# A change to a kernel

A Trainium2 kernel in raw Bass. Each change is traced through the code before it is run; then its result is given, and at the end why.

## The inputs

The reference program's inputs, by name, type and shape:

~~~text
x: float32 [8, 512, 32, 32]
L0_conv_in_w: float32 [512, 512]
L0_conv_in_b: float32 [512]
L0_conv_c1_w: float32 [256, 256]
L0_conv_c1_b: float32 [256]
L0_conv_c2_w: float32 [256, 256, 2, 2]
L0_conv_c2_b: float32 [256]
L0_conv_c3_w: float32 [256, 256, 2, 2]
L0_conv_c3_b: float32 [256]
L0_conv_out_w: float32 [512, 256]
L0_conv_out_b: float32 [512]
L0_conv_xw1: float32 [40, 256]
L0_conv_dtw1: float32 [256, 8]
L0_conv_dtb1: float32 [256]
L0_conv_Al1: float32 [256, 16]
L0_conv_Dv1: float32 [256]
L0_conv_g1: float32 [256]
L0_conv_be1: float32 [256]
L0_conv_xw2: float32 [40, 256]
L0_conv_dtw2: float32 [256, 8]
L0_conv_dtb2: float32 [256]
L0_conv_Al2: float32 [256, 16]
L0_conv_Dv2: float32 [256]
L0_conv_g2: float32 [256]
L0_conv_be2: float32 [256]
L0_conv_xw3: float32 [40, 256]
L0_conv_dtw3: float32 [256, 8]
L0_conv_dtb3: float32 [256]
L0_conv_Al3: float32 [256, 16]
L0_conv_Dv3: float32 [256]
L0_conv_g3: float32 [256]
L0_conv_be3: float32 [256]
L1_conv_qkv_w: float32 [1536, 512]
L1_conv_h_pos: float32 [32, 1, 512]
L1_conv_w_pos: float32 [1, 32, 512]
L2_conv_dw_w: float32 [512, 1, 3, 3]
L2_conv_dw_b: float32 [512]
L2_conv_ln_g: float32 [512]
L2_conv_ln_b: float32 [512]
L2_conv_off_w: float32 [512, 288]
L2_conv_off_b: float32 [288]
L2_conv_mask_w: float32 [512, 144]
L2_conv_mask_b: float32 [144]
L2_conv_in_w: float32 [512, 512]
L2_conv_in_b: float32 [512]
L2_conv_out_w: float32 [512, 512]
L2_conv_out_b: float32 [512]
~~~

## The kernel

This version passes the check below. Parts that the changes do not touch are left out, as marked.

~~~python
from contextlib import ExitStack
import numpy as np
import concourse.bass as bass
from concourse import mybir
ALU = mybir.AluOpType
ACT = mybir.ActivationFunctionType
AX = mybir.AxisListType
F32 = mybir.dt.float32
BF16 = mybir.dt.bfloat16
I32 = mybir.dt.int32
U32 = mybir.dt.uint32
FOREGROUND = [mybir.EngineType.PE, mybir.EngineType.Activation, mybir.EngineType.DVE, mybir.EngineType.SP]
P = 128
NB, C, H, W = 8, 512, 32, 32
N = H * W
CT = C // P
NH = N // 2
PT = N // P
EPS_GN, EPS_LN = 1e-5, 1e-5
DI, DT = 256, 2
NS, RDT = 16, 8
BC = 2 * NS
KX = BC + RDT
LEN = {1: N, 2: N // 4, 3: N // 16}
HEADS, HD = 8, C // 8
G, CG, KP = 16, C // 16, 9
TW = W + 1
PW = W + 2
NOFF, NMSK = G * KP * 2, G * KP
ITERS, EPS_T, EPS_D = 20, 1e-12, 1e-12
FACTOR = 0.15
def _log1p_coefficients():
    deg = 8
    e = (np.cos(np.pi * (np.arange(400) + 0.5) / 400) + 1) / 2
    fit = np.polynomial.chebyshev.Chebyshev.fit(e, np.log1p(e) / e, deg, domain=[0, 1])
    return [float(np.float32(c)) for c in fit.convert(kind=np.polynomial.Polynomial).coef]
LOG1P = _log1p_coefficients()
COLS = {}
def _columns():
    at = 0
    for name, n in [("in_b", 4), ("c1_b", 2), ("c2_b", 2), ("c3_b", 2), ("out_b", 4),
                    ("dtb1", 2), ("dtb2", 2), ("dtb3", 2), ("Al1", 32), ("Al2", 32), ("Al3", 32),
                    ("Dv1", 2), ("Dv2", 2), ("Dv3", 2), ("g1", 2), ("g2", 2), ("g3", 2),
                    ("be1", 2), ("be2", 2), ("be3", 2), ("h_pos", CT * H), ("w_pos", CT * W),
                    ("dw_w", CT * KP), ("dw_b", CT), ("ln_g", CT), ("ln_b", CT), ("out_b2", CT)]:
        COLS[name] = (at, n)
        at += n
    return at
NCOL = _columns()
class Order:
    def __init__(self, eng, sem):
        self.eng, self.sem, self.n = eng, sem, 0
    def mark(self, ins):
        ins.then_inc(self.sem, 1)
        self.n += 1
        return self.n
    def wait(self, n=None):
        self.eng.wait_ge(self.sem, self.n if n is None else n)
    def step(self, ins):
        self.mark(ins)
        self.wait()
class Gather:
    NG = 5
    def __init__(self, bd, image):
        self.bd, self.image, nc = bd, image, bd.nc
        self.sems = bd.gather_sems
        self.gathered = self.sems[0:self.NG]
        self.prod, self.summed, self.listed, self.granted, self.scaled = self.sems[self.NG:self.NG + 5]
        self.stored = self.sems[self.NG + 5:]
        self.units = PT * G
        self.begun = self.kept = self.issued = self.ticks = 0
        self.target = self.scaled_to = self.stage_first = self.shared = 0
        self.split = {}
    def plan(self, units, ticks=0, blocks=0):
        bd, nc, pool = self.bd, self.bd.nc, self.bd.nc.gpsimd
        self.scaled_to = self.stage_first = self.target
        self.target = min(self.units, self.target + units)
        if blocks:
            for n in range(self.scaled_to, self.target):
                self.shared += 1
                self.split[n] = (blocks, self.shared)
        rows = [(n, k) for n in range(self.issued, min(self.units, self.target + self.NG - 1)) for k in range(KP)]
        if not self.issued:
            pool.wait_ge(self.listed, 1)
        seen = 0
        for i, (n, k) in enumerate(rows):
            m, g = n // G, n % G
            if k == 0 and n:
                pool.wait_ge(self.gathered[(n - 1) % self.NG], 16 * KP * ((n - 1) // self.NG + 1))
            if k == 0 and n >= self.NG:
                pool.wait_ge(self.summed, n - self.NG + 1)
            if i * ticks // len(rows) > seen:
                seen = i * ticks // len(rows)
                pool.wait_ge(self.granted, self.ticks + seen)
            nc.gpsimd.indirect_dma_start(
                bd.gat[n % self.NG][:, k * 4 * CG:(k + 1) * 4 * CG], None, bd.rows,
                bass.IndirectOffsetOnAxis(ap=bd.idx[:, m, g * KP + k:g * KP + k + 1], axis=0))\
                .then_inc(self.gathered[n % self.NG], 16)
        self.issued += len(rows) // KP
        self.ticks += ticks
    def scale(self, act, done, of):
        bd, nc = self.bd, self.bd.nc
        weights = bd.wts[:].rearrange("p n k -> p (n k)")
        goal = self.stage_first + (self.target - self.stage_first) * done // of
        for n in range(self.scaled_to, goal):
            gat, (blocks, _) = bd.gat[n % self.NG], self.split[n]
            act.wait_ge(self.gathered[n % self.NG], 16 * KP * (n // self.NG + 1))
            for k in range(blocks):
                block, i = gat[:, k * CG:(k + 1) * CG], n * KP * 4 + k
                ins = nc.scalar.activation(block, block, ACT.Copy, scale=weights[:, i:i + 1])
            ins.then_inc(self.scaled, 1)
        self.scaled_to = max(goal, self.scaled_to)
    def weigh(self, dve):
        bd, nc, n = self.bd, self.bd.nc, self.begun
        m, g = n // G, n % G
        gat = bd.gat[n % self.NG]
        blocks, turn = self.split.get(n, (0, 0))
        dve.wait_ge(self.gathered[n % self.NG], 16 * KP * (n // self.NG + 1))
        v = gat[:].rearrange("p (k c) -> p k c", c=CG)[:, blocks:, :]
        wv = bd.wts[:].rearrange("p n (k a) -> p (n k) a", a=1)[:, n * KP * 4 + blocks:(n + 1) * KP * 4, :]\
            .to_broadcast([P, KP * 4 - blocks, CG])
        nc.vector.tensor_tensor(v, v, wv, ALU.mult).then_inc(self.prod, 1)
        if g == 0 and m >= 2:
            dve.wait_ge(self.stored[m % 2], 16 * (m // 2))
        dve.wait_ge(self.prod, n + 1)
        if blocks:
            dve.wait_ge(self.scaled, turn)
        nc.vector.tensor_reduce(bd.dcn[m % 2][:, g * CG:(g + 1) * CG],
                                gat[:].rearrange("p (k c) -> p c k", c=CG), AX.X, ALU.add).then_inc(self.summed, 1)
        self.begun += 1
    def rest(self, dve):
        while self.begun < self.target:
            self.weigh(dve)
    def keep(self, sp):
        while (self.kept + 1) * G <= self.target:
            m = self.kept
            sp.wait_ge(self.summed, G * (m + 1))
            dst = self.bd.io["sampled"][bass.ds(self.image, 1)].rearrange("a n c -> (a n) c")
            sp.dma_start(dst[m * P:(m + 1) * P, :], self.bd.dcn[m % 2][:])\
                .then_inc(self.stored[m % 2], 16)
            self.kept += 1
        if self.target == self.units:
            for i in range(2):
                sp.wait_ge(self.stored[i], 16 * (PT // 2))
    def close(self):
        nc = self.bd.nc
        nums = [s.num for s in self.sems]
        with nc.Block() as block:
            @block.gpsimd
            def _(pool):
                pool.dma_reset(range(min(nums), max(nums) + 1))
        self.bd.meet(self.sems)
class Stage:
    def __init__(self, nc):
        self.nc = nc
    def __enter__(self):
        return self
    def __exit__(self, kind, value, trace):
        if kind is None:
            self.nc.multi_engine_barrier(FOREGROUND)
        return False
    def tensor(self, program):
        program(self.nc.tensor)
    def vector(self, program):
        program(self.nc.vector)
    def scalar(self, program):
        program(self.nc.scalar)
    def sync(self, program):
        program(self.nc.sync)
class Spread:
    def __init__(self, bd, dve, steps):
        self.bg, self.dve, self.steps, self.at = bd.bg, dve, steps, 0
        self.first = self.bg.begun if self.bg else 0
    def __call__(self):
        if self.bg:
            self.at += 1
            goal = self.first + (self.bg.target - self.first) * self.at // self.steps
            while self.bg.begun < goal:
                self.bg.weigh(self.dve)
    def end(self):
        if self.bg:
            self.bg.rest(self.dve)
class ScanPass:
    def __init__(self, tag, fi, wi, dirs):
        self.tag, self.fi, self.wi, self.w, self.dirs = tag, fi, wi, wi - 1, dirs
        self.L = LEN[fi]
        self.hl = min(self.L, NH)
        self.halves = self.L // self.hl
        self.nn = N // self.L
        self.chunks = NS // self.nn
    def shaped(self, z):
        return z[:, 0:N].rearrange("p (n s) -> p n s", n=self.nn)
    def banked(self, z):
        return z[:, 0:self.L].rearrange("p (h f) -> p h f", h=self.halves)
    def ybank(self, d, h):
        return d if len(self.dirs) == 2 else h
    def inner(self, d):
        if self.nn == 1:
            return slice(0, self.L)
        return slice(1, self.L) if self.dirs[d] > 0 else slice(0, self.L - 1)
    def first(self, d):
        return slice(0, 1) if self.dirs[d] > 0 else slice(self.L - 1, self.L)
class Builder:
    def __init__(self, nc, io):
        self.nc, self.io = nc, io
        self.sems = []
        self.held = ExitStack()
        self.stage = 0
        names = [f"gathered{i}" for i in range(Gather.NG)] + ["gat_prod", "gat_summed", "gat_listed", "gat_granted", "gat_scaled", "dcn_stored0", "dcn_stored1"]
        self.gather_sems = [nc.alloc_semaphore(n) for n in names]
        self.bg = None
        self.share = WITHOUT
        self.table_zero = nc.alloc_semaphore("table_zero")
        self.fetched = [nc.alloc_semaphore(f"late_fetched{i}") for i in range(2)]
    def sem(self, name):
        s = self.held.enter_context(self.nc.semaphore(f"{name}_{self.stage}"))
        self.sems.append(s)
        return s
    def zero_tables(self, sp):
        zero, wide = self.gat[0], KP * 4 * CG
        flat = self.io["tables"].rearrange("s r f -> (s r f)").rearrange("(p n) -> p n", p=P)
        full = flat.shape[1] // wide
        src = zero[:].rearrange("p (a f) -> p a f", a=1).to_broadcast([P, full, wide])
        sp.dma_start(flat[:, 0:full * wide].rearrange("p (a f) -> p a f", f=wide), src).then_inc(self.table_zero, 16)
        left = flat.shape[1] - full * wide
        if left:
            sp.dma_start(flat[:, full * wide:], zero[:, 0:left]).then_inc(self.table_zero, 16)
    def end_stage(self):
        self.meet(self.sems)
        self.held.close()
        self.sems = []
        self.stage += 1
    def meet(self, sems):
        nums = [s.num for s in sems]
        kept = self.gather_sems if sems is not self.gather_sems else []
        assert not any(min(nums) <= s.num <= max(nums) for s in kept)
        engines = FOREGROUND if kept else list(self.nc.engines.keys())
        self.nc.multi_engine_barrier(engines, sems_to_clear=range(min(nums), max(nums) + 1))
    def sb(self, ctx, name, shape, dt=F32):
        return ctx.enter_context(self.nc.sbuf_tensor(f"{name}_{self.stage}", shape, dt))
    def tick(self, eng):
        if self.bg:
            eng.sem_inc(self.bg.granted, 1)
    def scale(self, act, done, of):
        if self.bg:
            self.bg.scale(act, done, of)
    def background(self, block, units, first=None, then=None, ticks=0, blocks=0):
        if not self.bg or not units:
            for fn in (first, then):
                if fn:
                    block.sync(fn)
            return
        self.bg.plan(units, ticks, blocks)
        @block.sync
        def _(sp):
            if first:
                first(sp)
            self.bg.keep(sp)
            if then:
                then(sp)
    def gather_only(self, units):
        with Stage(self.nc) as block:
            self.background(block, units)
            @block.vector
            def _(dve):
                self.bg.rest(dve)
    def col(self, name, i=0, n=1):
        at = COLS[name][0]
        return self.cols[:, at + i:at + i + n]
    def constants(self, ctx):
        nc, io = self.nc, self.io
        self.PS = ctx.enter_context(nc.psum_tensor("PS", [P, 8, 512], F32))
        self.cols = self.sb(ctx, "cols", [P, NCOL])
        self.ident = self.sb(ctx, "ident", [P, P])
        self.grp = self.sb(ctx, "grp", [P, P])
        self.ones = self.sb(ctx, "ones", [P, P])
        self.sel = self.sb(ctx, "sel", [3 * BC, BC])
        self.pick = self.sb(ctx, "pick", [3 * BC, BC], BF16)
        self.mean256 = self.sb(ctx, "mean256", [P, P])
        self.mean512 = self.sb(ctx, "mean512", [P, P])
        self.eps = self.sb(ctx, "eps", [P, 2])
        self.A = self.sb(ctx, "A", [P, 3, DT * NS])
        self.basepos = self.sb(ctx, "basepos", [P, PT, 2 * KP])
        self.goff = self.sb(ctx, "goff", [P, G * KP])
        self.slot = self.sb(ctx, "slot", [P, 1])
        self.idx = self.sb(ctx, "idx", [P, PT, NMSK], U32)
        self.wts = self.sb(ctx, "wts", [P, PT * NMSK, 4])
        self.gat = [self.sb(ctx, f"gat{i}", [P, KP * 4 * CG]) for i in range(Gather.NG)]
        self.dcn = [self.sb(ctx, f"dcn{i}", [P, C]) for i in range(2)]
        self.inb2 = self.sb(ctx, "inb2", [1, C])
# ... lines 291 to 295 left out
        with nc.Block() as block:
            @block.sync
            def _(sp):
                for dst, src in ((cols, io["cols"]), (self.ident, io["ident"]), (self.grp, io["grp"]),
                                 (self.basepos, io["basepos"]), (self.goff, io["goff"]),
                                 (self.sel, io["sel"])):
                    sp.dma_start(dst[:], src[:]).then_inc(loaded, 16)
                sp.dma_start(self.inb2[:], io["in_b2"][:]).then_inc(loaded, 16)
                sp.dma_start(self.omb[:, 0:NOFF], io["off_b"][:].to_broadcast([P, NOFF])).then_inc(loaded, 16)
                sp.dma_start(self.omb[:, NOFF:], io["mask_b"][:].to_broadcast([P, NMSK])).then_inc(loaded, 16)
                sp.wait_ge(made, 1)
            @block.vector
            def _(dve):
                nc.vector.memset(self.gat[0][:], 0.0).then_inc(made, 1)
                nc.vector.memset(self.slot[:], 0.0).then_inc(vorder, 1)
                nc.vector.memset(self.ones[:], 1.0).then_inc(vorder, 1)
                nc.vector.memset(self.mean256[:], 1.0 / DI).then_inc(vorder, 1)
                nc.vector.memset(self.mean512[:], 1.0 / C).then_inc(vorder, 1)
                nc.vector.memset(self.eps[:, 0:1], EPS_LN).then_inc(vorder, 1)
                nc.vector.memset(self.eps[:, 1:2], EPS_D).then_inc(vorder, 1)
                dve.wait_ge(loaded, 16 * 9)
                nc.vector.tensor_copy(self.pick[:], self.sel[:]).then_inc(vorder, 1)
                dve.wait_ge(vorder, 7)
            @block.scalar
            def _(act):
                act.wait_ge(loaded, 16 * 9)
                for i in (1, 2, 3):
                    nc.scalar.activation(self.A[:, i - 1, :], self.col(f"Al{i}", 0, DT * NS), ACT.Exp)\
                        .then_inc(a_made, 1)
                act.wait_ge(a_made, 3)
            @block.gpsimd
            def _(pool):
                pool.wait_ge(a_made, 3)
                nc.gpsimd.tensor_scalar(self.A[:], self.A[:], -1.0, 1.0, ALU.mult, ALU.mult).then_inc(a_signed, 1)
                pool.wait_ge(a_signed, 1)
    def group_norm(self, ctx, tag, XN, sync=None, first=None):
        nc, X, PS = self.nc, self.X, self.PS
# ... lines 333 to 372 left out
            def _(pe):
                pe.wait_ge(stats, 1)
                nc.tensor.matmul(PS[:, 0, 0:2 * CT], self.grp[:], ms[:].rearrange("p a t -> p (a t)"),
                                 start=True, stop=True).then_inc(summed, 1)
            @block.scalar
            def _(act):
                act.wait_ge(var_ready, 1)
                nc.scalar.activation(sc[:, 2, :], sc[:, 1, :], ACT.Sqrt, bias=self.eps[:, 0:1])\
                    .then_inc(sd_ready, 1)
# ... lines 382 to 414 left out
                def _(dve):
                    for t in range(DT):
                        nc.vector.tensor_tensor(acc[1][:, t, :], acc[1][:, t, :], gate[:, t, :], ALU.mult)\
                            .then_inc(gated, 1)
                    spread = Spread(self, dve, 2 * CT)
                    for g in range(2 * CT):
                        dve.wait_ge(proj, g + 1)
                        x = X[:, g // 2, (g % 2) * NH:(g % 2 + 1) * NH]
                        nc.vector.scalar_tensor_tensor(out=x, in0=PS[:, g, :], scalar=self.col("out_b", g // 2),
                                                       in1=x, op0=ALU.add, op1=ALU.add).then_inc(added, 1)
                        spread()
                    spread.end()
                @block.tensor
                def _(pe):
                    pe.wait_ge(gated, DT)
                    for g in range(2 * CT):
                        co, h = g // 2, g % 2
                        for k in range(DT):
                            mm = nc.tensor.matmul(PS[:, g, :], w_out[:, k, co * P:(co + 1) * P],
                                                  acc[1][:, k, h * NH:(h + 1) * NH],
                                                  start=(k == 0), stop=(k == DT - 1))
                        mm.then_inc(proj, 1)
    def l0_convs(self, ctx, b, gate, f, w_out, xw, dtw):
# ... lines 438 to 443 left out
        XN = self.sb(ctx, "XN0", [P, CT, N])
# ... lines 445 to 447 left out
        def loads(sp):
            sp.dma_start(w_in[:], io["in_w"][:]).then_inc(win_loaded, 16)
            for dst, name in ((w_c1, "c1_w"), (w_c2, "c2_w"), (w_c3, "c3_w"),
                              (w_out, "out_w"), (xw, "xw"), (dtw, "dtw")):
                sp.dma_start(dst[:], io[name][:]).then_inc(w_loaded, 16)
        def first_loads(sp):
            for t in range(CT):
                sp.dma_start(X[:, t, :], src[:, t, :]).then_inc(x_loaded, 16)
            loads(sp)
# ... lines 457 to 461 left out
        with Stage(nc) as block:
            self.background(block, self.share["conv"], ticks=16)
            @block.vector
            def _(dve):
                Spread(self, dve, 1).end()
# ... lines 467 to 493 left out
            def _(act):
                for n, (kind, co, h) in enumerate(groups):
                    act.wait_ge(conv_done, n + 1)
                    half = slice(h * NH, (h + 1) * NH)
                    if kind == "in" and co < DT:
                        dst, fn, bias = xin[:, co, half], ACT.Identity, self.col("in_b", co)
                    elif kind == "in":
# ... lines 501 to 509 left out
    def l0_steps(self, passes, xw, dtw, ebufs, rbufs, begin):
# ... lines 511 to 513 left out
        before = [sum(p.halves for p in passes[:i]) for i in range(len(passes) + 1)]
        with Stage(nc) as block:
# ... lines 516 to 518 left out
                def rows(i):
                    p = passes[i]
                    if i >= 2:
                        pe.wait_ge(xd_out, before[i - 1])
                        pe.wait_ge(left_out, before[i - 1])
                    for h in range(p.halves):
                        for k in range(DT):
                            mm = nc.tensor.matmul(PS[0:KX, 2 * (i % 2) + h, 0:p.hl], xw[:, p.w, k, :],
                                                  p.f[:, k, h * p.hl:(h + 1) * p.hl],
                                                  start=(k == 0), stop=(k == DT - 1))
                        mm.then_inc(xd_done, 1)
# ... lines 530 to 543 left out
                def copy(i):
                    p = passes[i]
                    for h in range(p.halves):
                        act.wait_ge(xd_done, before[i] + h + 1)
                        sl = slice(h * p.hl, (h + 1) * p.hl)
                        nc.scalar.activation(p.xd[0:RDT, sl], PS[BC:KX, 2 * (i % 2) + h, 0:p.hl], ACT.Copy)\
                            .then_inc(xd_out, 1)
                        nc.scalar.activation(p.bc[0:BC, sl], PS[0:BC, 2 * (i % 2) + h, 0:p.hl], ACT.Copy)\
                            .then_inc(lead_out, 1)
# ... lines 553 to 572 left out
            def _(dve):
                o = Order(dve, order_s)
                spread = Spread(self, dve, len(passes))
                for i, p in enumerate(passes):
# ... lines 577 to 584 left out
                    for t in range(DT):
                        dve.wait_ge(sp_in, 3 * (DT * i + t) + 3)
                        if i and not t:
                            dve.wait_ge(sp_out, DT * i)
                        o.mark(nc.vector.tensor_scalar(q[t], e[t], LOG1P[-1], None, ALU.mult))
# ... lines 590 to 611 left out
    def l0_recurrence(self, passes, dA, hs, hc):
# ... lines 613 to 624 left out
        with Stage(nc) as block:
            self.background(block, self.share["scan"], ticks=len(runs), blocks=20)
            @block.tensor
            def _(pe):
                def broadcast(k, which, bank, done):
                    n, p, t, c = tiles[k]
                    per = max(1, NH // p.L)
                    for i in range(2):
                        for j in range(per):
                            row = which * NS + c * p.nn + (i * per + j if p.nn > 1 else 0)
                            pos = slice(0, p.L) if p.nn > 1 else slice(i * NH, (i + 1) * NH)
                            mm = nc.tensor.matmul(PS[:, bank + i, j * p.hl:(j + 1) * p.hl],
                                                  self.pick[:, row:row + 1].to_broadcast([3 * BC, P]),
                                                  p.bc[:, pos], start=True, stop=True)
                    mm.then_inc(done, 1)
# ... lines 640 to 642 left out
                for u, (k, n, p, t, c, d) in enumerate(runs):
                    final = u + 1 == tile_runs[k]
                    if final and k + 2 < len(tiles):
                        pe.wait_ge(scanned, u + 1)
                        broadcast(k + 2, 0, 2 + 2 * (k % 2), b_done)
                    pe.wait_ge(hc_ready, u + 1)
                    if final and k + 1 < len(tiles):
                        broadcast(k + 1, 1, 6, c_done)
                    if c == 0 and n:
                        pe.wait_ge(y_kept, 2 * n)
                    src = p.shaped(hc[u % 2])
                    for j in range(p.nn):
                        for h in range(p.halves):
                            mm = nc.tensor.matmul(PS[:, p.ybank(d, h), 0:p.hl], self.ident[:],
                                                  src[:, j, h * p.hl:(h + 1) * p.hl],
                                                  start=(c == 0 and j == 0),
                                                  stop=(c == p.chunks - 1 and j == p.nn - 1))
                    mm.then_inc(y_done, 1)
            @block.scalar
            def _(act):
                for u, (k, n, p, t, c, d) in enumerate(runs):
                    if u >= 4:
                        act.wait_ge(scanned, u - 3)
                    z, inner = p.shaped(dA[u % 4]), p.inner(d)
                    if p.nn > 1 and u - pass_starts[p.tag] < 4:
                        nc.scalar.activation(z[:, :, p.first(d)],
                                             self.ones[:, 0:p.nn].rearrange("p (n a) -> p n a", a=1), ACT.Copy, scale=0.0)
# ... lines 670 to 679 left out
            def _(dve):
                spread = Spread(self, dve, len(runs))
                def weigh(k):
                    n, p, t, c = tiles[k]
                    dve.wait_ge(b_done, k + 1)
                    src = p.dx[:, t, :].rearrange("p (a s) -> p a s", a=1).to_broadcast([P, p.nn, p.L])
                    z = p.shaped(dB[k % 2])
                    nc.vector.tensor_tensor(z, z, src, ALU.mult).then_inc(weighed, 1)
                def multiply(u):
                    k = runs[u][0]
                    dve.wait_ge(scanned, u + 1)
                    dve.wait_ge(c_done, k + 1)
                    if u >= 2:
                        dve.wait_ge(y_done, u - 1)
                    nc.vector.tensor_tensor(hc[u % 2][:], hs[u % 2][:], Cb, ALU.mult).then_inc(hc_ready, 1)
                def keep(n):
                    p, t = parts[n]
                    dve.wait_ge(y_done, part_runs[n])
                    for d in range(len(p.dirs)):
                        for h in range(p.halves):
                            sl = slice(h * p.hl, (h + 1) * p.hl)
                            nc.vector.scalar_tensor_tensor(
                                out=p.y[d][:, t, sl], in0=p.f[:, t, sl], scalar=self.col(f"Dv{p.wi}", t),
                                in1=PS[:, p.ybank(d, h), 0:p.hl], op0=ALU.mult, op1=ALU.add)\
                                .then_inc(y_kept, 1)
                weigh(0)
                for u, (k, n, p, t, c, d) in enumerate(runs):
# ... lines 707 to 714 left out
                    if u:
                        multiply(u - 1)
                    if n and u == part_runs[n - 1] + 1:
                        keep(n - 1)
                    if d == 0 and k + 1 < len(tiles):
                        weigh(k + 1)
                    spread()
# ... lines 722 to 725 left out
    def l0_norms(self, ctx, passes, acc):
# ... lines 727 to 733 left out
        with Stage(nc) as block:
# ... lines 735 to 737 left out
                def mean(n):
                    p, d = items[n]
                    if n >= 2:
                        pe.wait_ge(cent, DT * (n - 1))
                    for h in range(p.halves):
                        for t in range(DT):
                            mm = nc.tensor.matmul(PS[:, 4 * (n % 2) + h, 0:p.hl], self.mean256[:],
                                                  p.y[d][:, t, h * p.hl:(h + 1) * p.hl],
                                                  start=(t == 0), stop=(t == DT - 1))
                    mm.then_inc(mean_done, 1)
# ... lines 748 to 762 left out
                def squares(n):
                    p, d = items[n]
                    if n >= 2:
                        act.wait_ge(var_done, n - 1)
                    for t in range(DT):
                        act.wait_ge(cent, DT * n + t + 1)
                        nc.scalar.activation(sqs[n % 2][t][:, 0:p.L], p.y[d][:, t, :], ACT.Square)\
                            .then_inc(sq_ready, 1)
# ... lines 771 to 784 left out
            def _(dve):
                o = Order(dve, order_s)
                spread = Spread(self, dve, count)
                def centre(n):
                    p, d = items[n]
                    dve.wait_ge(mean_done, n + 1)
                    for t in range(DT):
                        yt = p.banked(p.y[d][:, t, :])
                        nc.vector.tensor_tensor(yt, yt, PS[:, 4 * (n % 2):4 * (n % 2) + p.halves, 0:p.hl],
                                                ALU.subtract).then_inc(cent, 1)
                centre(0)
                for n, (p, d) in enumerate(items):
# ... lines 797 to 799 left out
                    a = acc[p.fi]
                    fresh = p.tag != "1b" and d == 0
                    for t in range(DT):
                        yt = p.y[d][:, t, :]
# ... lines 804 to 809 left out
                    if not fresh:
                        first = o.n - DT
                        for t in range(DT):
                            o.wait(first + t + 1)
                            o.mark(nc.vector.tensor_tensor(a[:, t, :], a[:, t, :], p.y[d][:, t, :], ALU.add))
                    if p.tag in ("2", "1b") and d == len(p.dirs) - 1:
                        o.wait()
                        side = {1: W, 2: W // 2}[p.fi]
# ... lines 818 to 827 left out
    def layer1(self):
        nc, io, PS, X = self.nc, self.io, self.PS, self.X
        with ExitStack() as ctx:
            XN = self.sb(ctx, "XN1", [P, CT, N])
# ... lines 832 to 835 left out
            ET = [[self.sb(ctx, f"ET{i}{r}", [P, PT, 2 * P]) for r in range(2)] for i in range(2)]
            E = [self.sb(ctx, f"E{i}", [P, N]) for i in range(4)]
# ... lines 838 to 848 left out
            def load(sp):
                sp.dma_start(wq[:], io["qkv_w"][:]).then_inc(w_loaded, 16)
# ... lines 851 to 853 left out
            def quarter_at(j):
                if j % 2 == 0 and j // PT + 1 < pairs:
                    return j // PT + 1, (j % PT) // 2
            def chunk_at(j):
                if j % 2 == 1 and j >= 3:
                    return (j - 3) // 2
            with Stage(nc) as block:
                self.background(block, self.share["attention"], ticks=PT + 2 * steps)
                @block.tensor
                def _(pe):
                    def quarter(hp, r):
                        if r == 0 and hp:
                            pe.wait_ge(k_out, 2 * hp)
                        elif r in (1, 2):
# ... lines 868 to 890 left out
                    def turn(i):
                        pe.wait_ge(e_ready, i + 1)
                        if i:
                            pe.wait_ge(t_out0, i)
                            pe.wait_ge(t_out1, i)
                        for m in range(PT):
                            mm = nc.tensor.transpose(PS[:, 4 + m // 4, (m % 4) * P:(m % 4 + 1) * P],
                                                     E[i % 4][:, m * P:(m + 1) * P], self.ident[:])
                        mm.then_inc(t_done, 1)
# ... lines 900 to 913 left out
                    def inverses(c):
                        pe.wait_ge(rden_ready, c + 1)
                        if c:
                            pe.wait_ge(o_out, c)
                        for a in range(2):
                            for r in range(2):
                                i = 4 * c + 2 * a + r
                                mm = nc.tensor.matmul(PS[HD * r:HD * (r + 1), 6, (2 + a) * P:(3 + a) * P],
                                                      rden[:, i:i + 1].to_broadcast([P, HD]), self.ident[:],
                                                      start=True, stop=True, skip_group_check=True)
                                if a == 1:
                                    mm.then_inc(r_done, 1)
# ... lines 926 to 947 left out
                def _(act):
                    def q_copy(hp, r):
                        act.wait_ge(p_done, 4 * hp + r + 1)
                        nc.scalar.activation(q[hp % 2][:, r * NH:(r + 1) * NH], PS[:, 7, :], ACT.Copy)\
                            .then_inc(q_out, 1)
                    def turn_copy(i):
                        c, r = i // 4, i % 2
                        act.wait_ge(t_done, i + 1)
                        if c >= 2:
                            act.wait_ge(o_done[r], c - 1)
                        nc.scalar.activation(ET[c % 2][r][:, PT // 2:, (i % 4 // 2) * P:(i % 4 // 2 + 1) * P],
                                             PS[:, 5, :].rearrange("p (m f) -> p m f", f=P), ACT.Copy)\
                            .then_inc(t_out1, 1)
                    def exponential(i):
                        act.wait_ge(max_ready, i + 1)
                        if i >= 4:
                            act.wait_ge(t_done, i - 3)
                        r = i % 2
                        nc.scalar.activation(E[i % 4][:].rearrange("p (h f) -> p h f", h=2),
                                             PS[:, 2 * r:2 * r + 2, :], ACT.Exp, bias=nmax[:, i:i + 1],
                                             accum_out=den[:, i:i + 1]).then_inc(e_ready, 1)
                        self.tick(act)
                    def inverse_copy(c):
                        act.wait_ge(r_done, 2 * (c + 1))
                        for r in range(2):
                            act.wait_ge(o_done[r], c + 1)
                        if c:
                            act.wait_ge(o_out, c)
                        nc.scalar.activation(rrow[:], PS[:, 6, 2 * P:4 * P], ACT.Copy).then_inc(r_out, 1)
# ... lines 977 to 983 left out
                    for j in range(steps + 2):
# ... lines 985 to 991 left out
                        if 1 <= j <= steps:
                            turn_copy(2 * j - 1)
                        if quarter_at(j) and quarter_at(j)[1] < 2:
                            q_copy(*quarter_at(j))
                @block.vector
                def _(dve):
# ... lines 998 to 1000 left out
                    def k_copy(hp, r):
                        dve.wait_ge(p_done, 4 * hp + r + 1)
                        half, rows = r - 2, H // 2
                        k3 = kk[hp % 2][:, half * NH:(half + 1) * NH].rearrange("p (h w) -> p h w", w=W)
                        hpos = self.col("h_pos", hp * H + half * rows, rows).rearrange("p (h a) -> p h a", a=1)\
                            .to_broadcast([P, rows, W])
                        wpos = self.col("w_pos", hp * W, W).rearrange("p (a w) -> p a w", a=1)\
                            .to_broadcast([P, rows, W])
                        o.step(nc.vector.tensor_tensor(k3, PS[:, 7, :].rearrange("p (h w) -> p h w", w=W),
                                                       hpos, ALU.add))
                        nc.vector.tensor_tensor(k3, k3, wpos, ALU.add).then_inc(k_out, 1)
                    def maximum(i):
                        r = i % 2
                        dve.wait_ge(s_done[r], i // 2 + 1)
                        nc.vector.tensor_reduce(nmax[:, i:i + 1], PS[:, 2 * r:2 * r + 2, :], AX.XY, ALU.max,
                                                negate=True).then_inc(max_ready, 1)
                    def turn_copy(i):
                        c, r = i // 4, i % 2
                        dve.wait_ge(t_done, i + 1)
                        if c >= 2:
                            dve.wait_ge(o_done[r], c - 1)
                        nc.vector.tensor_copy(ET[c % 2][r][:, 0:PT // 2, (i % 4 // 2) * P:(i % 4 // 2 + 1) * P],
                                              PS[:, 4, :].rearrange("p (m f) -> p m f", f=P)).then_inc(t_out0, 1)
                    def invert(c):
                        dve.wait_ge(e_ready, 4 * (c + 1))
                        nc.vector.reciprocal(rden[:, 4 * c:4 * c + 4], den[:, 4 * c:4 * c + 4]).then_inc(rden_ready, 1)
                    def output(c):
                        hp, at = c // (PT // 2), c % (PT // 2) * 2 * P
                        for r in range(2):
                            dve.wait_ge(o_done[r], c + 1)
                        dve.wait_ge(r_out, c + 1)
                        o.step(nc.vector.tensor_tensor(ov[:], PS[:, 6, 0:2 * P], rrow[:], ALU.mult))
                        x = X[:, hp, at:at + 2 * P]
                        nc.vector.tensor_tensor(x, x, ov[:], ALU.add).then_inc(o_out, 1)
# ... lines 1035 to 1038 left out
                    for j in range(steps + 3):
                        if 1 <= j <= steps:
                            turn_copy(2 * j - 2)
                        if j < steps:
                            maximum(2 * j)
                            maximum(2 * j + 1)
                        if j >= 2 and j % 2 == 0 and j // 2 - 1 < chunks:
                            invert(j // 2 - 1)
                        if 1 <= j <= steps:
                            turn_copy(2 * j - 1)
                        if j and chunk_at(j - 1) is not None:
                            output(chunk_at(j - 1))
                        if quarter_at(j) and quarter_at(j)[1] >= 2:
                            k_copy(*quarter_at(j))
                        if j < steps:
# ... lines 1054 to 1056 left out
    def l2_prepare(self, b):
        with ExitStack() as ctx:
            self.l2_prepare_in(ctx, b)
    def l2_prepare_in(self, ctx, b):
# ... lines 1061 to 1071 left out
        XN = self.sb(ctx, "XN2", [P, CT, N])
        def load(sp):
            for dst, src in ((w_in[:], io["in_w2"]), (w_om[:, :, 0:NOFF], io["off_w"]),
                             (w_om[:, :, NOFF:], io["mask_w"])):
                sp.dma_start(dst, src[:]).then_inc(w_loaded, 16)
            sp.dma_start(io["keep"][bass.ds(b, 1)].rearrange("a p t f -> p (a t) f"), X[:]).then_inc(x_kept, 16)
# ... lines 1078 to 1092 left out
        with Stage(nc) as block:
# ... lines 1094 to 1169 left out
            def _(dve):
# ... lines 1171 to 1173 left out
                for pair in range(0, CT, 2):
                    before = o.n
                    for n, (dy, dx) in enumerate(taps):
                        for t in (pair, pair + 1):
# ... lines 1178 to 1180 left out
                            win = XN[:, t, :].rearrange("p (h w) -> p h w", w=W)[
                                :, ys.start + dy:ys.stop + dy, xs.start + dx:xs.stop + dx]
                            wk = self.col("dw_w", t * KP + 3 * (dy + 1) + dx + 1)
                            if n == 0:
                                if pair:
# ... lines 1186 to 1189 left out
                            ins = nc.vector.scalar_tensor_tensor(out=out, in0=win, scalar=wk, in1=out,
                                                                 op0=ALU.mult, op1=ALU.add)
                            if n == KP - 1:
                                ins.then_inc(dw_sum, 1)
                            else:
# ... lines 1195 to 1215 left out
                dve.wait_ge(om_ready, PT)
                msk = om[:, :, NOFF:].rearrange("p m (g k) -> p m g k", k=KP)
                mx3 = mx[:].rearrange("p (m g) -> p m g", g=G)
                mxb = mx[:].rearrange("p (m g a) -> p m g a", g=G, a=1).to_broadcast([P, PT, G, KP])
                e = tmp[:, 0:PT * NMSK]
                e4 = e.rearrange("p (m g k) -> p m g k", g=G, k=KP)
                o.step(nc.vector.tensor_reduce(mx3, msk, AX.X, ALU.max))
                nc.vector.tensor_tensor(e4, msk, mxb, ALU.subtract).then_inc(e_in, 1)
                p4 = pos[:].rearrange("p (m g k) -> p m g k", m=PT, g=G)
                off = om[:, :, 0:NOFF].rearrange("p m (g k) -> p m g k", g=G)
                base = self.basepos[:].rearrange("p m (a k) -> p m a k", a=1).to_broadcast([P, PT, G, 2 * KP])
                o.step(nc.vector.tensor_tensor(p4, off, base, ALU.add))
                o.step(nc.vector.tensor_scalar(pos[:], pos[:], 0.0, float(H + 1), ALU.max, ALU.min))
# ... lines 1229 to 1264 left out
            def _(dve):
                o = Order(dve, wts_order)
                nc.vector.tensor_copy(idx[:], rowf.rearrange("p (m f) -> p m f", m=PT)).then_inc(self.bg.listed, 1)
                o.mark(nc.vector.tensor_tensor(wts[:, :, 1], e, wx, ALU.mult))
                o.step(nc.vector.tensor_tensor(wts[:, :, 3], low, wx, ALU.mult))
                o.mark(nc.vector.tensor_tensor(wts[:, :, 0], e, wts[:, :, 1], ALU.subtract))
                o.step(nc.vector.tensor_tensor(wts[:, :, 2], low, wts[:, :, 3], ALU.subtract))
                self.bg.rest(dve)
# ... lines 1273 to 1281 left out
                def loads(sp):
                    sp.dma_start(dc[:], io["sampled"][bass.ds(b, 1)].rearrange("a (m p) f -> p (a m) f", p=P))\
                        .then_inc(d_loaded, 16)
                    sp.dma_start(w_out[:], io["out_w2"][:]).then_inc(w_loaded, 16)
                    sp.dma_start(X[:], io["keep"][bass.ds(b, 1)].rearrange("a p t f -> p (a t) f"))\
                        .then_inc(x_back, 16)
                self.background(block, self.share["project"], first=loads)
                @block.vector
                def _(dve):
                    spread = Spread(self, dve, 1)
                    spread()
                    dve.wait_ge(x_back, 16)
                    for n in range(2 * CT):
                        dve.wait_ge(p_done, n + 1)
                        x = X[:, n // 2, (n % 2) * NH:(n % 2 + 1) * NH]
                        nc.vector.scalar_tensor_tensor(out=x, in0=PS[:, n, :], scalar=self.col("out_b2", n // 2),
                                                       in1=x, op0=ALU.add, op1=ALU.add).then_inc(p_added, 1)
                    spread.end()
                    dve.wait_ge(p_added, 2 * CT)
# ... lines 1301 to 1317 left out
                def _(act):
                    for m in range(PT):
                        act.wait_ge(d_turned, m + 1)
                        nc.scalar.activation(dcnT[:, :, m * P:(m + 1) * P],
                                             PS[:, m, :].rearrange("p (k f) -> p k f", k=CT), ACT.Copy)\
                            .then_inc(d_out, 1)
    def layer3(self, b):
        with ExitStack() as ctx:
            U, M, sc, rinv = self.l3_weights(ctx, b)
            self.l3_power(ctx, b, U, M, sc, rinv, self.X)
    def layer3_begin(self, b):
        with ExitStack() as ctx:
            self.l3_weights(ctx, b, keep=True)
    def layer3_end(self, b, spare):
        with ExitStack() as ctx:
            U = self.sb(ctx, "U", [P, CT, N])
            M, X, sc, rinv = spare[b % 2]
            self.l3_power(ctx, b, U, M, sc, rinv, X, spare)
    def l3_fetch(self, sp, b, spare):
        io = self.io
        M, X, sc, rinv = spare[b % 2]
        for dst, name in ((M, "weighted"), (sc, "scales"), (rinv, "inverses"), (X, "keep")):
            sp.dma_start(dst[:], io[name][bass.ds(b, 1)].rearrange("a p t f -> p (a t) f") if name != "inverses" else
                         io[name][bass.ds(b, 1)].rearrange("a p t -> p (a t)")).then_inc(self.fetched[b % 2], 16)
    def l3_weights(self, ctx, b, keep=False):
        nc, io, PS, X = self.nc, self.io, self.PS, self.X
        U = self.sb(ctx, "U", [P, CT, N])
        D = self.sb(ctx, "D", [P, PT, N])
        M = self.sb(ctx, "M", [P, PT, N])
# ... lines 1347 to 1357 left out
        def load(sp):
            sp.dma_start(D[:], io["dist"][:]).then_inc(d_loaded, 16)
        sc = self.group_norm(ctx, "3", U, sync=load)
        def store_half(sp):
            sp.dma_start(io["keep"][bass.ds(b, 1)].rearrange("a p t f -> p (a t) f"), X[:]).then_inc(half_kept, 16)
            sp.dma_start(io["scales"][bass.ds(b, 1)].rearrange("a p t f -> p (a t) f"), sc[:]).then_inc(half_kept, 16)
            rows = io["weighted"][bass.ds(b, 1)].rearrange("a p t f -> p (a t) f")
            for i in range(PT):
                sp.wait_ge(m_ready, i + 1)
                sp.dma_start(rows[:, i, :], M[:, i, :]).then_inc(half_kept, 16)
            sp.wait_ge(rinv_ready, 1)
            sp.dma_start(io["inverses"][bass.ds(b, 1)].rearrange("a p t -> p (a t)"), rinv[:]).then_inc(half_kept, 16)
            sp.wait_ge(half_kept, 16 * (PT + 3))
# ... lines 1371 to 1416 left out
                def weigh(i):
                    dve.wait_ge(fd_root, i + 1)
                    nc.vector.tensor_tensor_reduce(M[:, i, :], fd[i % 2][:], D[:, i, :], 1.0, 0.0, ALU.mult,
                                                   ALU.add, cs[:, i:i + 1]).then_inc(m_ready, 1)
# ... lines 1421 to 1457 left out
        def prefetch(sp):
            if b == 0:
                self.l3_fetch(sp, b, spare)
            if b + 1 < BATCHES - 1:
                self.l3_fetch(sp, b + 1, spare)
# ... lines 1463 to 1467 left out
                def total(k):
                    pe.wait_ge(raw_ready, k + 1)
                    nc.tensor.matmul(PS[:, 3, 0:PT], self.ones[:], raw[:], start=True, stop=True)\
                        .then_inc(tot_done, 1)
# ... lines 1472 to 1521 left out
                def normal(k):
                    dve.wait_ge(tot_done, k + 1)
                    o.step(nc.vector.tensor_reduce(tot[:, 0:1], PS[:, 3, 0:PT], AX.X, ALU.add))
                    o.step(nc.vector.tensor_scalar(tot[:, 1:2], tot[:, 0:1], EPS_T, None, ALU.max))
                    o.step(nc.vector.reciprocal(rs[:, k % 2:k % 2 + 1], tot[:, 1:2]))
# ... lines 1527 to 1559 left out
    def store(self, sp, b, X, ready, stored):
        dst = self.io["out"][bass.ds(b, 1)].rearrange("a (t p) f -> p (a t) f", p=P)
        for t in range(CT):
            if ready is not None:
                sp.wait_ge(ready, t + 1)
            sp.dma_start(dst[:, t, :], X[:, t, :]).then_inc(stored, 16)
        sp.wait_ge(stored, 16 * CT)
WITHOUT = {"finish": 1, "norm0": 2, "conv": 6, "steps": 9, "scan": 46, "norms": 6, "out": 2, "norm1": 2, "attention": 34,
           "norm2": 1, "prepare": 18}
BESIDE = {"finish": 1, "project": 3, "norm3": 1, "gram": 7, "norm0": 2, "conv": 5, "steps": 8, "scan": 45,
          "norms": 6, "out": 2, "norm1": 1, "attention": 30, "norm2": 1, "prepare": 16}
LAST = {"power": 17, "project": 0, "norm3": 0, "gram": 0}
BATCHES = NB
SLOTS = 2
def image(bd, b, share):
    bd.share = share
    if bd.bg:
        bd.bg.image = b - 1
    bd.layer0(b, first=not bd.bg)
    bd.end_stage()
    bd.layer1()
    bd.end_stage()
    bd.l2_prepare(b)
    bd.end_stage()
def begin_rest(bd, b):
    bd.share = BESIDE
    bd.bg.image = b + 1
    bd.l2_output(b)
    bd.end_stage()
    bd.layer3_begin(b)
    bd.end_stage()
def program(nc, io):
    ctx = ExitStack()
    rows = TW * TW * G
    internal = lambda name, shape: nc.dram_tensor(name, shape, F32, kind="Internal").ap()
# ... lines 1595 to 1623 left out
def _tiles(a, t):
    a = np.asarray(a)
    return np.ascontiguousarray(a.reshape(t, P, *a.shape[1:]).swapaxes(0, 1))
def _layout(i):
# ... lines 1628 to 1646 left out
    per = {"in_b": a[L0 + "in_b"], "c1_b": a[L0 + "c1_b"], "c2_b": a[L0 + "c2_b"], "c3_b": a[L0 + "c3_b"],
           "out_b": a[L0 + "out_b"], "h_pos": a[L1 + "h_pos"].reshape(H, C).T, "w_pos": a[L1 + "w_pos"].reshape(W, C).T,
           "dw_w": a[L2 + "dw_w"].reshape(C, KP), "dw_b": a[L2 + "dw_b"], "ln_g": a[L2 + "ln_g"],
           "ln_b": a[L2 + "ln_b"], "out_b2": a[L2 + "out_b"]}
    for k in (1, 2, 3):
# ... lines 1652 to 1660 left out
def _shape_constants():
    f = np.float32
    out = {"ident": np.eye(P, dtype=f), "sel": np.tile(np.eye(BC, dtype=f), (3, 1))}
    grp = np.arange(P) // 16
    out["grp"] = ((grp[:, None] == grp[None, :]) / 16.0).astype(f)
    px = np.arange(N)
    k = np.arange(KP)
    base = np.zeros((N, KP, 2), f)
    base[:, :, 0] = (px % W)[:, None] + 1 + (k // 3 - 1)[None, :]
    base[:, :, 1] = (px // W)[:, None] + 1 + (k % 3 - 1)[None, :]
    out["basepos"] = _tiles(base.reshape(N, 2 * KP), PT)
    out["goff"] = np.ascontiguousarray(np.broadcast_to(np.repeat(np.arange(G), KP).astype(f), (P, G * KP)))
    d2 = (px[:, None] // W - px[None, :] // W) ** 2 + (px[:, None] % W - px[None, :] % W) ** 2
    out["dist"] = _tiles(np.exp(-d2.astype(f) / f(2.0 * FACTOR * N)).astype(f), PT)
    return out
def kernel(**inputs):
# ... lines 1677 to 1681 left out
    for name, a in {**_layout(inputs), **_shape_constants()}.items():
        a = np.ascontiguousarray(a)
        arrays[f"in_{name}_dram"] = a
        io[name] = nc.dram_tensor(f"in_{name}_dram", a.shape, _mybir.dt.from_np(a.dtype), kind="ExternalInput").ap()
    io["table"] = nc.dram_tensor("corner_table", (TW * TW * G, 4 * CG), _mybir.dt.float32, kind="Internal").ap()
    for name, shape in (("keep", (NB, P, CT, N)), ("dcn", (N, C))):
        io[name] = nc.dram_tensor(f"{name}_scratch", shape, _mybir.dt.float32, kind="Internal").ap()
    io["out"] = nc.dram_tensor("out_0_dram", (NB, C, N), _mybir.dt.float32, kind="ExternalOutput").ap()
# ... lines 1690 to 1693 left out
~~~

## The check

Each version is built for the chip and then run in the instruction-level simulator with its race detector on. The run must end, and the outputs must be finite and agree with the reference within bounds. A version can fail by a data race, a semaphore race, a deadlock, NaN or inf, wrong values, a read of memory that it has not written, or a refusal by the build. The simulator fills memory that was never written with NaN and refuses most reads of bytes that still belong to an earlier tile. The race detector takes semaphore waits and drains, with what follows from them, as order. Queue order serves between TensorE's matmuls and transposes, except in the row-tile case below; on another engine it does not order a compute instruction's write after an earlier compute instruction's read, whatever the distance. It also counts as data races, when nothing orders them, two engines on one PSUM bank and 32-partition quadrant, reads included; two matmuls from different row tiles of one tiling mode into one bank and quadrant; and two Pool instructions in which different Q7 cores both read or both write the same 16 partitions, the cores being counted from each operand's start partition. A wait on an engine's compute instruction covers its earlier compute instructions. Most reads of SBUF or PSUM bytes last written under another tensor's name are refused, padding included.

## Change 1, to the kernel above

~~~diff
--- before.py
+++ after.py
@@ -86,7 +86,7 @@
         for i, (n, k) in enumerate(rows):
             m, g = n // G, n % G
             if k == 0 and n:
-                pool.wait_ge(self.gathered[(n - 1) % self.NG], 16 * KP * ((n - 1) // self.NG + 1))
+                pool.wait_ge(self.gathered[(n - 1) % self.NG], 16 * KP * ((n - 1) // self.NG + 1) - 16)
             if k == 0 and n >= self.NG:
                 pool.wait_ge(self.summed, n - self.NG + 1)
             if i * ticks // len(rows) > seen:
~~~

### Trace

1. The diff has one hunk, in `Gather.plan`. The Pool wait before the first gather of unit n (k == 0, n > 0) is lowered by 16. It touches the five `gathered` semaphores as Pool sees them. Buffers `gat`, `idx`, the number of increments, shapes and the waits in `scale` and `weigh` are unaltered.

2. First trips, with NG = 5 and KP = 9. Unit 0 issues nine `indirect_dma_start`, each `.then_inc(self.gathered[n % self.NG], 16)`, so `gathered[0]` goes 0 to 144. At n = 1 the old wait was 144 on `gathered[0]`; the new one is 128. At n = 2 Pool waits for 128 on `gathered[1]`. At n = 6 it waits on `gathered[0]` for 16·9·2 − 16 = 272, where unit 5 raises it from 144 to 288. At n = 127, unit 126 sits on `gathered[1]`: round 126//5 + 1 = 26, total 3744, wait 3728.

3. Does unit n now overwrite a buffer still being filled? Unit n writes `bd.gat[n % self.NG]`, and unit n−1's straggler writes `gat[(n-1) % 5]`, a different tensor. Reuse of slot n % 5 is guarded by `pool.wait_ge(self.summed, n - self.NG + 1)`: at n = 5, `summed` ≥ 1. That increment comes from the reduce of unit 0, after `dve.wait_ge(self.gathered[n % self.NG], 16 * KP * (n // self.NG + 1))`, the full 144. No data race arises here.

4. Can a consumer read a partly gathered tile? `weigh` and `scale` both still wait for the full multiple of 144. At unit 5 that is 288 on `gathered[0]`, and unit 5 cannot be issued before unit 0 has been summed. So 144 for unit 0 can be met only by all nine of unit 0's gathers, and 288 by all eighteen. Values remain right.

5. Could the reset or the next image's `idx` meet a straggler? Unit 127 never had a following Pool wait; its completion is known through DVE's full wait, then `summed`, then SP's `keep`. Those lines are untouched, so `close` gains no new hazard from the printed lines. The per-image rewrite of `idx` comes after `rest` has weighed the units, as far as printed.

6. Does the lower wait block? 128 is reached earlier than 144, and every increment still occurs. No new cycle appears. One more gather in flight (up to ten of 128 rows instead of nine) adds descriptors to the Pool ring; the Trainium skill gives no count at which the ring would overflow for this shape, so nothing follows from it.

7. Which increments can meet the new wait? At n = 1, nine gathers may all be in flight: no Pool wait on `gathered[0]` separates them, because the wait runs only at k == 0. Each adds 16, and the threshold is 128 of 144. Would queue order force the first eight to be the ones counted? The Trainium skill's DMA page says that DMAs through the same engine are not ordered in completion, that SDMA engines finish independently, and that an intermediate semaphore value does not tell which bytes have landed when several DMAs in flight share one semaphore. So gathers 0–7, or 1–8, or a mix of partial +1s from all nine, can bring the value to 128.

8. Does any line close this? The old threshold equalled the sum of all increments issued so far on that semaphore, so only one set could meet it. With 128, the remaining +16 is unordered with Pool's wait: Pool may pass before or after it. The full wait by DVE comes on another engine and, with `ticks` or not, is not required before Pool at n = 1 (the `summed` wait starts at n = 5, and there covers only unit 0). At n = 6 the same holds for 272 among unit 5's nine gathers: `summed` ≥ 2 covers unit 1, not unit 5. Nothing closes it.

9. Weighing: data, bounds and progress are held by the full waits in `weigh` and by `summed`. The fault present on every schedule is the ambiguous wait on `gathered[0]` at 128, first met at n = 1 of the first `plan`. The check counts a wait that different increments can meet as a semaphore race, even though no data depends on it. The remaining doubt is whether the detector takes gathers on one Pool queue as finishing in order. The forecast is a semaphore race.

Verdict before the run: it fails with a semaphore race (chance of passing: 14 in 100).

### Result

The version failed with a semaphore race.

~~~text
SemaphoreRace: Pool (I-5728) waits for semaphore $100 gathered0 >= 128, which can be met by Pool (I-5701) (incremented it to 16), Pool (I-5704) (incremented it to 32), Pool (I-5707) (incremented it to 48), Pool (I-5710) (incremented it to 64), Pool (I-5713) (incremented it to 80), Pool (I-5716) (incremented it to 96), Pool (I-5719) (incremented it to 112), Pool (I-5722) (incremented it to 128) and also by Pool (I-5704) (incremented it to 32), Pool (I-5707) (incremented it to 48), Pool (I-5710) (incremented it to 64), Pool (I-5713) (incremented it to 80), Pool (I-5716) (incremented it to 96), Pool (I-5719) (incremented it to 112), Pool (I-5722) (incremented it to 128), Pool (I-5725) (incremented it to 144): on hardware the wait may pass after either.
~~~

## Trying a fix

Steps 7 and 8 found it: `gathered0 >= 128` follows nine gathers, so I-5701 to I-5722 or I-5704 to I-5725 can meet it. The wait must precede the ninth gather; the next unit can still start with that gather unfinished.

~~~diff
--- before.py
+++ after.py
@@ -86,6 +86,6 @@
         for i, (n, k) in enumerate(rows):
             m, g = n // G, n % G
-            if k == 0 and n:
-                pool.wait_ge(self.gathered[(n - 1) % self.NG], 16 * KP * ((n - 1) // self.NG + 1) - 16)
+            if k == KP - 1:
+                pool.wait_ge(self.gathered[n % self.NG], 16 * KP * (n // self.NG + 1) - 16)
             if k == 0 and n >= self.NG:
                 pool.wait_ge(self.summed, n - self.NG + 1)
~~~

At 128 only eight gathers have been issued, and the ninth increment is ordered after the wait. At unit 5, `summed >= 1` orders all nine gathers of unit 0 before the next round, so 272 is equally unambiguous. The full waits of `weigh` and `scale` stay. The eight gathers need nothing later, so no deadlock appears. The remaining risk is a left-out reliance on Pool having seen a full unit; unit 127 never gave it that. Chance of passing: 91 in 100.

The patched version passed the check.

The pass confirms that the wait at `k == KP - 1` is exact; the patched version was not run on a chip. It cures the fault: a unit still starts with the previous one's last gather unfinished. It gives up the ninth gather's overlap with the first eight of its own unit. "The wait must precede the ninth gather" is stricter than the rule: it would also serve if another wait ordered the ninth gather's increments after those of the first eight.

## Why change 1 failed

On a semaphore that several in-flight DMAs raise, as here, an increment that a wait for at least a count leaves out is safe only when it is ordered after the wait or after the increments counted. The message shows the rule applied. Before the change the wait left out nothing issued so far, and `summed` held back the slot's next round.

On a chip, likely no harm (not run): the wait guards no data in the printed lines, since `weigh` and `scale` wait for the full multiple of 144 and slot reuse waits on `summed`. Only the checker objects there.

The trace in hindsight. The forecast of the race was right, and steps 7 and 8 decided it. Recounted, 128 at n = 1, 272 at n = 6 and 3728 at n = 127 all hold.

Step 6 is false in "up to ten of 128 rows instead of nine": every unit's wait was lowered, and the `summed` wait before unit n covers only units up to n-5, so units n-4 to n-1 may each still have one gather's worth of increments outstanding while Pool issues the nine of unit n. Counting each such remainder as one gather, that is up to thirteen. In the patched version it is up to twelve, since the ninth gather of unit n waits for its first eight.

The result settles step 9's doubt: the detector does not take gathers on one Pool queue as finishing in order. Step 5 leaned partly on unprinted lines.

To carry over. When a change lowers a wait on a semaphore that several in-flight DMAs raise, check whether the new threshold is still the sum of all increments issued so far. If it leaves some out, each of those must be ordered after the wait or after the increments counted; otherwise different sets can meet it, even where no data depends on the wait.
